# A change to a kernel

A Trainium2 kernel in raw Bass. Each change is traced through the code before it is run; then its result is given, and at the end why.

## The inputs

From the reference program:

~~~python
kernel_name = 'mk_metaformer_d1_conv_nhwc256_r4_6f48cd'
~~~

The reference program's inputs, by name, type and shape:

~~~text
x: float32 [2, 128, 16, 64]
L0_conv_t_norm: float32 [6, 64]
L0_conv_t_Win: float32 [6, 64, 296]
L0_conv_t_cw: float32 [6, 4, 160]
L0_conv_t_cb: float32 [6, 160]
L0_conv_t_dtb: float32 [6, 8]
L0_conv_t_Alog: float32 [6, 8]
L0_conv_t_D: float32 [6, 8]
L0_conv_t_gn: float32 [6, 128]
L0_conv_t_Wout: float32 [6, 128, 64]
L0_conv_b_norm: float32 [6, 64]
L0_conv_b_Win: float32 [6, 64, 296]
L0_conv_b_cw: float32 [6, 4, 160]
L0_conv_b_cb: float32 [6, 160]
L0_conv_b_dtb: float32 [6, 8]
L0_conv_b_Alog: float32 [6, 8]
L0_conv_b_D: float32 [6, 8]
L0_conv_b_gn: float32 [6, 128]
L0_conv_b_Wout: float32 [6, 128, 64]
L0_ffn_gate_w: float32 [64, 16]
L0_ffn_gate_b: float32 [16]
L0_ffn_w1: float32 [16, 64, 128]
L0_ffn_w2: float32 [16, 64, 128]
L0_ffn_w3: float32 [16, 128, 64]
~~~

## The kernel

This version passes the check below. Parts that the changes do not touch are left out, as marked.

~~~python
from contextlib import ExitStack
import concourse.bass as bass
from concourse import mybir
ALU = mybir.AluOpType
ACT = mybir.ActivationFunctionType
AX = mybir.AxisListType
F32 = mybir.dt.float32
BF16 = mybir.dt.bfloat16
P = 128
QUAD = 32
HALF = 64
NBATCH = 2
C = 64
T = 128
BANDS = 16
TOK = T * BANDS
NL = 6
NPASS = 2 * NL
NBLOCK = NBATCH * NPASS
LAST = NBLOCK - 1
NPAIR = 8
DIN = 128
NST = 16
HEADS = 8
HD = DIN // HEADS
DCONV = 4
PADW = DCONV - 1
CONVD = DIN + 2 * NST
PROJ = 2 * DIN + 2 * NST + HEADS
E = 16
# ... lines 31 to 36 stand in the diff
R_TGT = NPART * HEADS
R_HIGH = QUAD
R_SEQ = R_HIGH + NPART * HEADS
R_TOK = HALF
LL, LH, HH = range(3)
BLOCKS = ((LL, LH, HH), (LL, HH))
EM_SLOTS = 4
RING = 4
# ... lines 45 to 48 left out
class Turns:
    def __init__(self):
        self.turn, self.next, self.count = {}, 0, [0] * RING
    def take(self, *key):
        self.turn[key] = (self.next, self.count[self.next])
# ... lines 54 to 59 left out
    def one(self, name, n, c=0):
        if n < NBLOCK:
            self.take(name, n, c)
    def two(self, name, n, c=0):
        if n < NBLOCK:
            self.take(name, n, c, 0)
            self.take(name, n, c, 1)
# ... lines 67 to 69 left out
                self.take(name, n, j)
def ring_turns():
    t = Turns()
# ... lines 73 to 90 stand in the diff
        t.seg(k, 3)
        t.seg(k, 4)
        if k == LAST:
            t.two("back", k)
        t.one("mean", n, 1)
# ... lines 96 to 115 left out
def build(nc, a, out):
    with ExitStack() as ctx:
        def sb(name, shape, dt=F32):
            return ctx.enter_context(nc.sbuf_tensor(name, shape, dt))
        def sem(name):
            return ctx.enter_context(nc.semaphore(name))
        turn, ring_total = ring_turns()
        ring = [ctx.enter_context(nc.psum_tensor(f"ring{i}", [P, CK], F32)) for i in range(RING)]
# ... lines 124 to 131 stand in the diff
        lows = sb("lows", [P, P])
        mean64 = sb("mean64", [P, P])
        ones64 = sb("ones64", [P, HALF])
        eps6 = sb("eps6", [P, 1])
        eps5 = sb("eps5", [P, 1])
        rtmpl = sb("rtmpl", [P, 3, HEADS, HALF], BF16)
# ... lines 138 to 148 left out
        x_t = sb("x_t", [P, TOK])
# ... lines 150 to 157 left out
        bc = [sb(f"bc{u}", [P, CK]) for u in range(2)]
# ... lines 159 to 168 left out
        rt = sb("rt", [P, 3, HEADS, NPAIR, HALF], BF16)
# ... lines 170 to 178 left out
        stat2 = sb("stat2", [P, NJ * 2])
        s_ld = [sem(f"x{b}_loaded") for b in range(NBATCH)]
        s_const = sem("constants_made")
        s_rep = sem("constants_copied")
        s_wld = [sem(f"weights{u}_loaded") for u in range(2)]
        s_wp = sem("weights_prepared")
# ... lines 185 to 192 stand in the diff
        s_dtf, s_dtv, s_dtn, s_dte, s_dtl, s_dt, s_dta = (sem(n) for n in (
            "dt_copied", "dt_biased", "dt_minus_abs", "dt_exp", "dt_log1p", "dt_ready", "dta_ready"))
        s_cum, s_hi, s_rest, s_mid, s_lo, s_lt = (sem(n) for n in (
            "cum_done", "cum_hi", "cum_rest", "cum_mid", "cum_lo", "cum_rows_ready"))
        s_xs, s_bc, s_zs = sem("xs_ready"), sem("bc_ready"), sem("zs_ready")
        s_cm = sem("c_rows_placed")
        s_cross = sem("residual_crossed")
        s_rt = sem("target_rows_placed")
        s_gram = sem("gram_copied")
        s_xt, s_xdt, s_w, s_y, s_yf, s_yg, s_ysq = (sem(n) for n in (
            "x_turned", "xdt_ready", "weighed", "y_ready", "y_bank_read", "y_gated", "y_squared"))
        s_o, s_lnr, s_r, s_on, s_x = (sem(n) for n in ("o_ready", "log_var", "r_ready", "o_normed", "x_updated"))
        sq = zs[0]
        x2 = xs[0]
        HE = E // 2
        def by_expert(ap):
            return ap.rearrange("p (e h) -> p e h", e=HE)
        w1s = [by_expert(xsq[:].rearrange("p a t -> p (a t)")), by_expert(rstd[:].rearrange("p a t -> p (a t)"))]
        w2s = [by_expert(t[:].rearrange("p a t -> p (a t)")[:, 0:HE * HID]) for t in (h_t, h_b)]
# ... lines 212 to 223 stand in the diff
                                  for i in range(4))
        mparts = gsf[:, 4 * NJ * E:4 * NJ * E + HJ * NPART * QUAD // 2].bitcast(BF16).rearrange(
            "p (j k) -> p j k", j=HJ)
        target = x_b[:, 0:TOK // 2].bitcast(BF16).rearrange("p (e t) -> p e t", e=E)
# ... lines 228 to 234 stand in the diff
        s_bt2, s_x1, s_gate, s_mix, s_prob = (sem(n) for n in (
            "conv_transposed", "x1_ready", "gate_ready", "mix_step", "prob_exp"))
        s_sel, s_gt, s_gc = (sem(n) for n in ("selectors_made", "mix_transposed", "mix_rows_copied"))
# ... lines 238 to 244 stand in the diff
        names = ("t", "b")
        def of_batch(t, n):
            return t[:, TOK // 2 * (n % 2):TOK // 2 * (n % 2 + 1)]
        def x_chunk(n, c):
            if kind(n) == 0:
                return of_batch(x_t, n)[:, CK * c:CK * (c + 1)].rearrange("p (v t) -> p v t", v=4)
# ... lines 251 to 259 left out
        def conv_in(n, half, k, first, count):
            rows = slice(HALF * half, HALF * (half + 1))
# ... lines 262 to 297 left out
        def _(sp):
# ... lines 299 to 301 left out
            def weights_in(g):
# ... lines 303 to 310 left out
                for d in range(2):
                    rows = slice(HALF * d, HALF * (d + 1))
# ... lines 313 to 343 left out
            def target_rows(n):
# ... lines 345 to 348 left out
                for blk in BLOCKS[kind(n)]:
                    rows = slice(0, R_TGT) if blk == LL else slice(R_HIGH, R_HIGH + R_TGT)
# ... lines 351 to 355 left out
            def gate_in():
                sp.wait_ge(s_const, n_const[4])
                for b in range(2):
                    sp.dma_start(gate_w[C * b:C * b + C, b, :], a["gate_w"]).then_inc(s_gw, 16)
                sp.dma_start(gate_b[:], a["gate_b"].partition_broadcast(P)).then_inc(s_gw, 16)
                sp.dma_start(w3s[:], a["w3"].rearrange("e h c -> h e c")).then_inc(s_gw, 16)
# ... lines 362 to 367 left out
            sp.wait_ge(s_rep, 12)
# ... lines 369 to 379 left out
                    target_rows(n)
            for c in range(2):
                q, count = turn["mean", LAST, c]
# ... lines 383 to 393 stand in the diff
                for half in range(2):
                    sp.dma_start(token_rows(out, q // 2, half, 4 * (q % 2), 4), x_in[:, 4 * q:4 * q + 4, half, :]
                                 ).then_inc(s_out, 16)
            sp.wait_ge(s_out, 16 * 2 * NCK)
        @block.gpsimd
        def _(pool):
            made = [0]
            def const(ins):
                made[0] += 1
                ins.then_inc(s_const, 1)
                pool.wait_ge(s_const, made[0])
            def select(ap, pattern, base, mult, op, fill):
                const(pool.affine_select(out=ap, in_=ap, compare_op=op, fill=fill, base=base, pattern=pattern,
                                         channel_multiplier=mult))
# ... lines 408 to 427 left out
            def parts_ones(s):
                const(pool.memset(parts[s][:], 0.0))
                for ab in range(2):
                    rows = slice(HALF * ab, HALF * (ab + 1))
# ... lines 432 to 479 left out
            select(tri[1][:], [[1, P]], 0, -1, ALU.is_ge, 0.0)
            select(tri[1][:].rearrange("p (a v) -> p a v", v=BANDS), [[-BANDS, P // BANDS], [0, BANDS]], 0, 1,
                   ALU.is_ge, 0.0)
            parts_ones(1)
            for ab in range(2):
                v = parts[1][HALF * ab:HALF * (ab + 1), :, R_SEQ:R_SEQ + 4]
# ... lines 486 to 491 stand in the diff
            n_const[4] = made[0]
            weights_made(1)
            def square_y(k, c):
# ... lines 495 to 498 left out
                pool.tensor_tensor(out=ysq[c % 2][:], in0=yg[c % 2][:], in1=yg[c % 2][:], op=ALU.mult
                                   ).then_inc(s_ysq, 1)
            def add_x(k, c):
                pool.wait_ge(s_on, 4 * k + c + 1)
                if kind(k) == 0 and c == 0:
# ... lines 504 to 526 stand in the diff
                add_x(k, 1)
                square_y(k, 2)
# ... lines 529 to 534 left out
        def _(pe):
            pe.wait_ge(s_const, N_FIRST)
# ... lines 537 to 540 left out
            def to_features(done, tiles, b, into):
                for j in range(NJ // 2):
                    t = pe.transpose(bank[into + j // 4][:, P * (j % 4):P * (j % 4) + P], tiles(NJ // 2 * b + j), ident[:])
                    if j % 4 == 3:
                        t.then_inc(done, 1)
            pe.wait_ge(s_ln1, LN_STEPS)
            to_features(s_tp, lambda j: sq[:, P * j:P * j + P], 0, 4)
            def take(*key):
                q, count = turn[key]
                if count:
                    pe.wait_ge(s_read[q], count)
# ... lines 552 to 565 left out
            def gate(b, o):
                for j in range(HJ):
                    mm = pe.matmul(o[:, 2 * E * j:2 * E * (j + 1)], x2[:, P * (HJ * b + j):P * (HJ * b + j + 1)],
# ... lines 569 to 583 left out
            def second_back(half):
                pe.wait_ge(s_x, 4 * NBLOCK)
                pe.wait_ge(s_on, 4 * NBLOCK)
                if half:
                    pe.wait_ge(s_x1, half)
                four_turned(oss, x_t, HJ + 4 * half).then_inc(s_bt2, 1)
            def second_features(half):
                pe.wait_ge(s_ln1, 4 * LN_STEPS)
                pe.wait_ge(s_x0, NCK + half)
                four_turned(oss, sq, HJ + 4 * half).then_inc(s_tp, 1)
# ... lines 594 to 600 left out
            def mean(n, c):
                pe.wait_ge(s_xsq, 2 * n + c + 1)
                o = take("mean", n, c)
                filled(pe.matmul(o, mean64[:], xsq[:, c, :], start=True, stop=True), "mean", n, c)
            def project_dt(n):
# ... lines 606 to 609 left out
                for j in range(4):
                    for half in range(2):
                        rows = slice(HALF * half, HALF * (half + 1))
                        mm = pe.matmul(o[half][QUAD * j:QUAD * (j + 1), 0:2 * T], wdt[u][rows, :],
# ... lines 614 to 624 left out
            def sum_dt(n):
                pe.wait_ge(s_dta, n + 1)
                o = take("cum", n, 0)
                mm = pe.matmul(o[:, 0:P], tri[kind(n)][:], dta[:], start=True, stop=(kind(n) == 1),
                               skip_group_check=True)
                if kind(n) == 0:
                    mm = pe.matmul(o[:, 0:P].rearrange("p (i a h) -> p i a h", a=2, h=HEADS)[:, :, 1, :], lows[:],
# ... lines 632 to 634 left out
            def turn_parts(n):
                pe.wait_ge(s_lo, n + 1)
                o = take("parts", n, 0).bitcast(BF16)
                for i in range(NPAIR):
                    tr = pe.transpose(o[0:HALF, P * i:P * (i + 1)], parts[kind(n)][:, i, :], identb[:])
                filled(tr, "parts", n, 0)
            def project_x(n, c):
                u = pass_of(n) % 2
                o = [take("x", n, c, half) for half in range(2)]
                for k in range(DCONV):
                    for half in range(2):
                        rows = slice(HALF * half, HALF * (half + 1))
                        mm = pe.matmul(o[half], wt[u][rows, k, 0:DIN], conv_in(n, half, k, 4 * c, 4),
                                       start=(k == 0), stop=(k == DCONV - 1))
                        if k == DCONV - 1:
                            filled(mm, "x", n, c, half)
            def project_z(n, c):
                u = pass_of(n) % 2
                o = [take("z", n, c, half) for half in range(2)]
                for half in range(2):
                    rows = slice(HALF * half, HALF * (half + 1))
                    mm = pe.matmul(o[half], win[u][rows, 0:DIN], conv_in(n, half, PADW, 4 * c, 4),
# ... lines 657 to 661 left out
            def project_bc(n):
                u = pass_of(n) % 2
                o = [take("bc", n, 0, half) for half in range(2)]
                for k in range(DCONV):
                    for j in range(4):
                        for half in range(2):
                            rows = slice(HALF * half, HALF * (half + 1))
                            mm = pe.matmul(o[half][QUAD * j:QUAD * (j + 1), 0:2 * T], wt[u][rows, k, DIN:CONVD],
                                           conv_in(n, half, k, 2 * j, 2), start=(k == 0), stop=(k == DCONV - 1))
                            if k == DCONV - 1 and j == 3:
                                filled(mm, "bc", n, 0, half)
            def gram(n):
# ... lines 674 to 676 left out
                for u in range(2):
                    at = (wide + HALF) * u
                    for half in range(2):
                        lo, hi = (0, wide) if half == 0 else (wide, wide + HALF)
                        for ab in range(2):
                            for j in range(4):
                                rows = slice(QUAD * j, QUAD * j + NST)
                                b, c = (pair_of(t[n % 2][rows, :], u) for t in (bc, cm))
                                mm = pe.matmul(o[j][HALF * ab:HALF * (ab + 1), at + lo:at + hi], b[:, half, ab, :],
# ... lines 686 to 697 left out
            def decays(n, i):
# ... lines 699 to 701 left out
                for blk in BLOCKS[kind(n)]:
                    o = take("seg", n, i, blk)
                    for ab in range(2):
                        mm = pe.matmul(o[HALF * ab:HALF * (ab + 1), :].rearrange("p (h t) -> p h t", h=HEADS),
                                       lt[:, n % 2, ab, i, :], rt[:, blk, :, i, :], start=True, stop=True)
                    filled(mm, "seg", n, i, blk)
            def mix_states(k, i):
# ... lines 709 to 716 left out
                for first in (0, 1):
                    lo, hi = (0, wide) if first == 0 else (wide, wide + HALF)
                    to = at + (HALF if first else 0)
                    for r in range(2):
                        for q in range(HEADS // 2):
                            for ab in range(2):
                                rows = slice(HALF * ab, HALF * (ab + 1))
                                mm = pe.matmul(ybank[QUAD * q:QUAD * (q + 1), ab, to:to + hi - lo],
# ... lines 725 to 727 left out
                mm.then_inc(s_y, 1)
            def project_out(k, c):
# ... lines 730 to 736 left out
                for half in range(2):
                    mm = pe.matmul(oss[HALF * half:HALF * (half + 1), 2 * T:4 * T], ones64[:],
                                   out_half(k, ysq[c % 2][:], half), start=True, stop=True)
                mm.then_inc(s_o, 1)
            pe.wait_ge(s_const, n_const[0])
# ... lines 742 to 764 stand in the diff
                turn_x(k, 1)
                if k:
# ... lines 767 to 818 left out
            project_out(LAST, 3)
            first_mix()
            read("mixt", LAST, 0)
            for q in range(RING):
                pe.wait_ge(s_read[q], ring_total[q])
# ... lines 824 to 830 stand in the diff
                if k == 2 * E:
                    pe.wait_ge(s_gc, 1)
                pe.matmul(bank[4 + k % 2][:], target[0:NPART * QUAD, k % E, :],
                          cum_t[0:NPART * QUAD, 4 * (k // E):4 * (k // E) + 4, :].rearrange("k j t -> k (j t)"),
                          start=True, stop=True).then_inc(s_gb, 1)
            def experts_in(k):
                e, cols = k % E, slice(CK * (k // E), CK * (k // E) + CK)
                for b in range(2):
                    rows = slice(C * b, C * b + C)
                    if k:
                        pe.wait_ge(s_sil, 2 * k - 1 + b)
                    pe.matmul(bank[2 * b][:], w1s[e // HE][rows, e % HE, :], x2[rows, cols], start=True, stop=True).then_inc(s_h1, 1)
                pe.wait_ge(s_xm, k + 1)
                for b in range(2):
                    rows = slice(C * b, C * b + C)
                    if k:
                        pe.wait_ge(s_hid, 2 * k - 1 + b)
                    pe.matmul(bank[2 * b + 1][:], w2s[e // HE][rows, e % HE, :], xm[k % 2][rows, :],
                              start=True, stop=True).then_inc(s_h2, 1)
            def expert_out(k):
                e, q = k % E, k // E
                pe.wait_ge(s_hid, 2 * k + 2)
# ... lines 853 to 859 stand in the diff
                pe.wait_ge(s_oc2, q + 1)
                if q == 0:
                    pe.wait_ge(s_mix, MIX_STEPS + 1)
# ... lines 863 to 866 left out
                for t in range(4):
                    tr = pe.transpose(bank[7][:, P * t:P * (t + 1)], moe[:, P * t:P * (t + 1)], ident[:])
# ... lines 869 to 890 stand in the diff
        def _(act):
            def norm_squares(k):
                tok = slice(TOK // 2 * (k % 2), TOK // 2 * (k % 2 + 1))
                act.wait_ge(s_ln1, LN_STEPS * k + 3)
                act.activation(x2[:, tok], sq[:, tok], ACT.Square).then_inc(s_ln1, 1)
            def norm_roots(k, eps):
                at = slice(NJ * (k % 2), NJ * (k % 2 + 1))
                act.wait_ge(s_ln1, LN_STEPS * k + 5)
                act.activation(stat2[:, at], stat2[:, at], ACT.Ln, bias=eps[:], scale=1.0 / C).then_inc(s_ln1, 1)
                act.wait_ge(s_ln1, LN_STEPS * k + 6)
                act.activation(stat2[:, at], stat2[:, at], ACT.Exp, scale=-0.5).then_inc(s_ln1, 1)
            act.preload_act_table_set("natural_log_exp_and_others")
            act.wait_ge(s_const, N_FIRST)
            norm_squares(0)
            norm_roots(0, eps6)
            def filled(*key):
                q, count = turn[key]
                act.wait_ge(s_full[q], count + 1)
                return ring[q][:]
            def emptied(ins, *key):
                ins.then_inc(s_read[turn[key][0]], 1)
            def square_x(n, c):
# ... lines 913 to 919 stand in the diff
                act.activation(in_chunk(n, xsq[:, c, :]), x_chunk(n, c), ACT.Square).then_inc(s_xsq, 1)
            def rstd_of(n, c):
                o = filled("mean", n, c)
                if n >= 1:
                    act.wait_ge(s_h, 2 * (n - 1) + c + 1)
                act.activation(rstd[:, c, :], o, ACT.Ln, bias=eps6[:]).then_inc(s_read[turn["mean", n, c][0]], 1)
                act.wait_ge(s_read[turn["mean", n, c][0]], turn["mean", n, c][1] + 1)
                act.activation(rstd[:, c, :], rstd[:, c, :], ACT.Exp, scale=-0.5).then_inc(s_rstd, 1)
            def copy_dt(n):
                for half in range(2):
                    o = filled("dt", n, 0, half)
                    if n >= 1 and half == 0:
                        q, count = turn["dt_turned", n - 1, 0]
                        act.wait_ge(s_full[q], count + 1)
                    act.activation(by_half(dtf[:], half, 0, 2), in_half(o[:, 0:2 * T]), ACT.Copy
                                   ).then_inc(s_read[turn["dt", n, 0, half][0]], 1)
                q, count = turn["dt", n, 0, 1]
                act.wait_ge(s_read[q], count + 1)
                act.nop().then_inc(s_dtf, 2)
            def softplus(n):
                act.wait_ge(s_dtn, n + 1)
                act.activation(dte[:], dtn[:], ACT.Exp).then_inc(s_dte, 1)
                act.wait_ge(s_dte, n + 1)
                act.activation(dte[:], dte[:], ACT.Ln, bias=1.0).then_inc(s_dtl, 1)
            def exp_a(g):
                u = g % 2
                act.wait_ge(s_wld[u], 16 * N_WLD * (g // 2 + 1))
                act.activation(head[u][:, 1, :], head[u][:, 1, :], ACT.Exp).then_inc(s_ea, 1)
# ... lines 948 to 975 left out
            def silu_z(n, c):
# ... lines 977 to 980 left out
                if c == 1:
                    q, count = turn["z", n, c, 1]
                    act.wait_ge(s_read[q], count + 1)
                    act.nop().then_inc(s_zs, 1)
            def silu_bc(n):
# ... lines 986 to 993 left out
                act.wait_ge(s_read[q], count + 1)
                act.nop().then_inc(s_bc, 2)
            def copy_gram(n):
                w = HALF * len(BLOCKS[kind(n)])
                for j in range(4):
                    o = filled("gram", n, j)
                    if n >= 2:
                        act.wait_ge(s_w, NPAIR * (n - 2) + 2 * j + 2)
                    emptied(act.activation(gs[n % 2][:, 2 * j:2 * j + 2, 0:w], o[:, 0:2 * w].rearrange(
                        "p (u t) -> p u t", u=2), ACT.Copy), "gram", n, j)
                    q, count = turn["gram", n, j]
                    act.wait_ge(s_read[q], count + 1)
                    act.nop().then_inc(s_gram, 1)
            def first_x2():
# ... lines 1008 to 1038 stand in the diff
                if k:
                    inverse_root(k - 1, 3)
                exps(k, 2)
                exps(k, 3)
# ... lines 1043 to 1052 stand in the diff
                exps(k, 6)
                inverse_root(k, 0)
                exps(k, 7)
                if k == LAST:
# ... lines 1057 to 1076 left out
                if more:
                    copy_gram(n)
                if n + 1 < NBLOCK:
                    rstd_of(n + 1, 0)
# ... lines 1081 to 1087 stand in the diff
            emptied(act.activation(cum_t[0:NPART * QUAD, 0:HJ, :].rearrange("p j t -> p (j t)"),
                                   o.bitcast(BF16)[0:NPART * QUAD, :], ACT.Copy), "mixt", LAST, 0)
            def second_cum():
                act.wait_ge(s_gt, 1)
                act.activation(cum_t[0:NPART * QUAD, HJ:, :].rearrange("p j t -> p (j t)"),
                               oss[:].bitcast(BF16)[0:NPART * QUAD, :], ACT.Copy).then_inc(s_gc, 1)
            def copy_sum(q):
                act.wait_ge(s_eo, E * (q + 1))
                if q:
                    act.wait_ge(s_ot, q)
                act.activation(moe, bank[6][:], ACT.Copy).then_inc(s_oc2, 1)
            for k in range(NCK * E):
                for b in range(2):
                    act.wait_ge(s_h1, 2 * k + b + 1)
                    if k >= 2:
                        act.wait_ge(s_hid, 2 * k - 3 + b)
                    act.activation(sil[k % 2][b], bank[2 * b][:], ACT.Silu).then_inc(s_sil, 1)
                if k % E == 0 and k:
                    copy_sum(k // E - 1)
                if k == 5:
                    norm_squares(3)
                if k == 7:
# ... lines 1110 to 1118 stand in the diff
            copy_sum(NCK - 1)
        @block.vector
        def _(dve):
            tm = sq[:].rearrange("p (t c) -> p t c", c=C)
# ... lines 1123 to 1129 left out
            def center(k):
                x, d, d2, st, st2 = norm_parts(k)
                dve.tensor_reduce(st, x, AX.X, ALU.add).then_inc(s_ln1, 1)
                dve.wait_ge(s_ln1, LN_STEPS * k + 1)
                dve.tensor_scalar(st, st, 1.0 / C, None, ALU.mult).then_inc(s_ln1, 1)
                dve.wait_ge(s_ln1, LN_STEPS * k + 2)
                dve.tensor_tensor(d, x, spread(st, C), ALU.subtract).then_inc(s_ln1, 1)
            def sum_squares(k):
                x, d, d2, st, st2 = norm_parts(k)
                dve.wait_ge(s_ln1, LN_STEPS * k + 4)
                dve.tensor_reduce(st2, d2, AX.X, ALU.add).then_inc(s_ln1, 1)
# ... lines 1141 to 1144 left out
            def from_banks(k, into, dst):
                for c in range(2):
                    at = CK * (2 * (k % 2) + c)
                    dve.wait_ge(s_tp, 2 * k + c + 1)
                    dve.tensor_copy(dst[:, at:at + CK], bank[into + c][:]).then_inc(s_x0, 1)
# ... lines 1150 to 1158 left out
            def h_of(n, c):
                dve.wait_ge(s_rstd, 2 * n + c + 1)
                if n >= 1:
                    dve.wait_ge(s_pdone, n)
                dve.tensor_tensor(h_chunk(n, c), x_chunk(n, c), in_chunk(n, rstd[:, c, :]), ALU.mult).then_inc(s_h, 1)
# ... lines 1164 to 1235 left out
            def add_skip(k, c):
                m = 4 * k + c
                dve.wait_ge(s_y, 2 * m + 2)
                for ab in range(2):
                    ins = dve.scalar_tensor_tensor(
# ... lines 1241 to 1253 left out
            def norm_out(k, c):
                m = 4 * k + c
                dve.wait_ge(s_r, m + 1)
                if m >= 2:
                    dve.wait_ge(s_x, m - 1)
                dve.tensor_tensor(on[c % 2][:], oss[:, 0:2 * T], rr[c % 2][:], ALU.mult).then_inc(s_on, 1)
            def x_columns(c):
                return x_in[:].rearrange("p j b c -> p (j b c)")[:, CK * c:CK * (c + 1)]
            def first_sum():
                for half in range(2):
                    o = filled("back", LAST, 0, half)
                    v = x_columns(half)
                    dve.tensor_tensor(v, o, v, ALU.add).then_inc(s_read[turn["back", LAST, 0, half][0]], 1)
                for half in range(2):
                    q, count = turn["back", LAST, 0, half]
                    dve.wait_ge(s_read[q], count + 1)
            def second_sum(half):
                dve.wait_ge(s_bt2, half + 1)
                v = x_columns(2 + half)
                dve.tensor_tensor(v, oss[:], v, ALU.add).then_inc(s_x1, 1)
                if half:
                    dve.wait_ge(s_x1, 2)
            def second_x2(half):
                dve.wait_ge(s_tp, NCK + half + 1)
                dve.tensor_copy(x2[:, CK * (2 + half):CK * (3 + half)], oss[:]).then_inc(s_x0, 1)
            made2 = [0]
            def mixed(ins):
                made2[0] += 1
                ins.then_inc(s_mix, 1)
# ... lines 1283 to 1288 stand in the diff
                mixed(dve.tensor_reduce(top[0][:], prob, AX.X, ALU.max))
                mixed(dve.tensor_tensor(prob, prob, over_e(top[0]), ALU.subtract))
            def first_logits():
                logits(filled("gate", LAST, 0))
                dve.nop().then_inc(s_read[turn["gate", LAST, 0][0]], 1)
# ... lines 1294 to 1324 stand in the diff
                left = work.rearrange("p (j b) e -> p j (b e)", b=2)
                def mix_part(i):
                    return mparts[:, :, QUAD * i:QUAD * (i + 1)]
                mixed(dve.tensor_copy(mix_part(0), mixv))
                mixed(dve.tensor_tensor(left, mixv, mix_part(0), ALU.subtract))
# ... lines 1330 to 1336 left out
            dve.wait_ge(s_const, n_const[1])
            for u in range(2):
                dve.memset(lt[0:HALF, u], 0.0).then_inc(s_rep, 1)
                dve.tensor_copy(lt[R_TOK:P, u].rearrange("p a i t -> p (a i) t"), tok1h[R_TOK:P, 0:HALF].rearrange(
                    "p (o t) -> p o t", o=1).to_broadcast([HALF, 2 * NPAIR, HALF])).then_inc(s_rep, 1)
            sum_squares(1)
# ... lines 1343 to 1356 stand in the diff
                n = k + 1
# ... lines 1358 to 1366 stand in the diff
                weigh(k, 1)
                weigh(k, 2)
                add_skip(k, 0)
                weigh(k, 3)
                if k == LAST:
# ... lines 1372 to 1403 left out
                if more:
                    norm_out(k, 2)
                add_skip(k, 3)
# ... lines 1407 to 1419 stand in the diff
            def add_sum(q):
                dve.wait_ge(s_ot, q + 1)
                v = x_in[:, 4 * q:4 * q + 4, :, :].rearrange("p j b c -> p (j b c)")
                dve.tensor_tensor(v, bank[7][:], v, ALU.add).then_inc(s_acc, 1)
            def weigh_x(k):
# ... lines 1425 to 1427 left out
                dve.tensor_tensor(xm[k % 2], x2[:, CK * (k // E):CK * (k // E) + CK], bank[4 + k % 2][:],
                                  ALU.mult).then_inc(s_xm, 1)
            weigh_x(0)
            for k in range(NCK * E):
                if k + 1 < NCK * E:
                    weigh_x(k + 1)
# ... lines 1434 to 1442 stand in the diff
                    second_sum(k - 1)
                if k == 4:
                    center(3)
                if k == 6:
                    sum_squares(3)
                if k == 8:
                    divide(3)
                if k in (9, 10):
# ... lines 1451 to 1467 stand in the diff
                for n in ("norm", "Win", "cw", "cb", "dtb", "Alog", "D", "gn", "Wout")] + [
    f"L0_ffn_{n}" for n in ("gate_w", "gate_b", "w1", "w2", "w3")]
# ... lines 1470 to 1485 left out
~~~

## The check

Each version is built for the chip and then run in the instruction-level simulator with its race detector on. The run must end, and the outputs must be finite and agree with the reference within bounds. A version can fail by a data race, a semaphore race, a deadlock, NaN or inf, wrong values, a read of memory that it has not written, or a refusal by the build. The simulator fills memory that was never written with NaN and refuses most reads of bytes that still belong to an earlier tile. The race detector takes semaphore waits and drains, with what follows from them, as order. Queue order serves between TensorE's matmuls and transposes, except in the row-tile case below; on another engine it does not order a compute instruction's write after an earlier compute instruction's read, whatever the distance. It also counts as data races, when nothing orders them, two engines on one PSUM bank and 32-partition quadrant, reads included; two matmuls from different row tiles of one tiling mode into one bank and quadrant; and two Pool instructions in which different Q7 cores both read or both write the same 16 partitions, the cores being counted from each operand's start partition. A wait on an engine's compute instruction covers its earlier compute instructions. Most reads of SBUF or PSUM bytes last written under another tensor's name are refused, padding included.

## Change 1, to the kernel above

~~~diff
--- before.py
+++ after.py
@@ -31,6 +31,7 @@
 HID = 128
 NPART = 3
 FAR = -30000.0
+LOWEST = -3.0e38
 CK = 512
 NCK = TOK // CK
 NJ = NBATCH * HALF // 8
@@ -73,18 +74,19 @@
     t.one("mean", 0, 0)
     t.one("mean", 0, 1)
     t.two("dt", 0)
+    for half in range(2):
+        t.turn["bc", 0, 0, half] = (RING + half, 0)
     t.one("dt_turned", 0)
-    t.two("bc", 0)
+    t.two("x", 0, 0)
     t.one("cum", 0)
-    t.two("x", 0, 0)
+    t.two("x", 0, 1)
     t.one("parts", 0)
-    t.two("x", 0, 1)
     t.two("z", 0, 0)
     t.two("z", 0, 1)
-    t.one("mean", 1, 0)
     t.four("gram", 0)
     t.seg(0, 0)
     t.seg(0, 1)
+    t.one("mean", 1, 0)
     for k in range(NBLOCK):
         n = k + 1
         t.seg(k, 2)
@@ -124,8 +126,7 @@
         xtb = ctx.enter_context(nc.psum_tensor("xtb", [P, CK], F32))
         ybank = ctx.enter_context(nc.psum_tensor("ybank", [P, 2, CK], F32))
         oss = ctx.enter_context(nc.psum_tensor("oss", [P, CK], F32))
-        def rbank(*key):
-            return ring[turn[key][0]]
+        ring += [ybank[:, 1, :], oss]
         ident = sb("ident", [P, P])
         identb = sb("identb", [P, P], BF16)
         tri = [sb("tri_time", [P, P]), sb("tri_bands", [P, P])]
@@ -185,8 +186,8 @@
         s_wstep = sem("weight_step")
         s_ea = sem("exp_a_log")
         s_ln1, s_tp, s_x0 = sem("norm_step"), sem("norm_transposed"), sem("x0_ready")
-        s_full = [sem(f"ring{i}_filled") for i in range(RING)]
-        s_read = [sem(f"ring{i}_read") for i in range(RING)]
+        s_full = [sem(f"ring{i}_filled") for i in range(RING + 2)]
+        s_read = [sem(f"ring{i}_read") for i in range(RING + 2)]
         s_xsq, s_ms, s_lnx, s_rstd, s_h = (sem(n) for n in (
             "x_squared", "x_mean_square", "x_log", "rstd_ready", "h_ready"))
         s_pdt, s_pdone = sem("dt_projected"), sem("block_projected")
@@ -212,12 +213,13 @@
         w3s = sb("w3s", [P, E, C])
         emf = em[:].rearrange("p a b c -> p (a b c)")
         sil = [[emf[:, CK * (2 * k + b):CK * (2 * k + b + 1)] for b in range(2)] for k in range(2)]
-        hidden = [[emf[:, CK * (4 + 2 * k + b):CK * (5 + 2 * k + b)] for b in range(2)] for k in range(2)]
+        hidden = [[emf[:, CK * (4 + 2 * k + b):CK * (5 + 2 * k + b)] for b in range(2)] for k in range(3)]
         moe = bc[0][:]
-        xm = [emf[:, CK * k:CK * (k + 1)] for k in (8, 9)]
+        xm = [emf[:, CK * k:CK * (k + 1)] for k in (10, 11)]
         gate_w = sb("gate_w", [P, 2, E])
         gate_b = sb("gate_b", [P, E])
         rank = sb("rank", [P, E])
+        chosen = sb("chosen", [P, E, 2], BF16)
         HJ = NJ // 2
         gsf = gs[0][:].rearrange("p a b -> p (a b)")
         prob, hot1, hot2, work = (gsf[:, NJ * E * i:NJ * E * (i + 1)].rearrange("p (t e) -> p t e", e=E)
@@ -228,7 +230,7 @@
         cum_t = lt[:].rearrange("p u a i t -> p (u a i t)").rearrange("p (j t) -> p j t", t=P)
         mix = sb("mix", [P, HJ, 2, E])
         top = [sb(f"top{i}", [P, NJ]) for i in range(4)]
-        MIX_STEPS = 28
+        MIX_STEPS = 22
         LN_STEPS = 8
         s_out = sem("out_stored")
         s_ew, s_gw = sem("expert_weights_loaded"), sem("gate_weights_loaded")
@@ -238,7 +240,7 @@
         s_xm, s_h1, s_h2, s_gb, s_sil, s_hid, s_eo, s_oc2, s_ot, s_acc = (sem(n) for n in (
             "x_weighted", "h1_ready", "h2_ready", "mix_spread", "silu_done", "hidden_ready", "expert_out",
             "sum_copied", "sum_transposed", "accumulated"))
-        bank = ring + [xtb, ybank[:, 0, :], ybank[:, 1, :], oss]
+        bank = ring[:RING] + [xtb, ybank[:, 0, :], ybank[:, 1, :], oss]
         N_FIRST = 7
         n_const = [0] * 5
         N_WLD = 22
@@ -383,11 +385,13 @@
                 sp.wait_ge(s_full[q], count + 1)
             sp.wait_ge(s_h, 2 * NBLOCK)
             sp.wait_ge(s_pdone, NBLOCK)
-            for b in range(2):
-                rows = slice(C * b, C * b + C)
-                for hi in range(2):
-                    es = slice(HE * hi, HE * (hi + 1))
+            for hi in range(2):
+                es = slice(HE * hi, HE * (hi + 1))
+                for b in range(2):
+                    rows = slice(C * b, C * b + C)
+                    sp.wait_ge(s_w, NPAIR * LAST + 4 * hi + 2 * b + 1)
                     sp.dma_start(w1s[hi][rows], a["w1"][es].rearrange("e c h -> c e h")).then_inc(s_ew, 16)
+                    sp.wait_ge(s_w, NPAIR * LAST + 4 * hi + 2 * b + 2)
                     sp.dma_start(w2s[hi][rows], a["w2"][es].rearrange("e c h -> c e h")).then_inc(s_ew, 16)
             for q in range(NCK):
                 sp.wait_ge(s_acc, q + 1)
@@ -486,6 +490,10 @@
                 const(pool.memset(v, 1.0))
                 select(v, [[0, NPAIR], [-BANDS, 4]], 0, 1, ALU.is_ge, 0.0)
                 select(v, [[0, NPAIR], [BANDS, 4]], BANDS - 1, -1, ALU.is_ge, 0.0)
+            const(pool.memset(chosen[:], 0.0))
+            for r in range(NPART):
+                v = chosen[QUAD * r:QUAD * (r + 1)]
+                select(v, [[-1, E], [-E, 2]], 0, 1, ALU.not_equal, 1.0)
             const(pool.memset(gate_w[:], 0.0))
             const(pool.iota(rank[:], pattern=[[-1, E]], base=E, channel_multiplier=0,
                             allow_small_or_imprecise_dtypes=True))
@@ -504,23 +512,9 @@
                     pool.wait_ge(s_cross, 64 * (2 * (k // 4) + k % 2 + 1))
                 pool.tensor_tensor(out=couple_to(k, c), in0=in_couple(k, on[c % 2][:]), in1=couple_from(k, c),
                                    op=ALU.add).then_inc(s_x, 1)
-            def selectors():
-                made_sel = [0]
-                def selector(ins):
-                    made_sel[0] += 1
-                    ins.then_inc(s_sel, 1)
-                    pool.wait_ge(s_sel, made_sel[0])
-                pool.wait_ge(s_x, 4 * LAST)
-                selector(pool.memset(target, 0.0))
-                for r in range(NPART):
-                    v = target[QUAD * r:QUAD * (r + 1)].rearrange("p e (b c) -> p e b c", b=2)
-                    selector(pool.affine_select(out=v, in_=v, compare_op=ALU.not_equal, fill=1.0, base=0,
-                                                pattern=[[-1, E], [-E, 2], [0, C]], channel_multiplier=1))
             for k in range(NBLOCK):
                 if k:
                     add_x(k - 1, 3)
-                if k == LAST:
-                    selectors()
                 square_y(k, 0)
                 add_x(k, 0)
                 square_y(k, 1)
@@ -742,23 +736,24 @@
             mean(0, 0)
             mean(0, 1)
             project_dt(0)
+            project_bc(0)
             turn_dt(0)
-            project_bc(0)
+            project_x(0, 0)
             sum_dt(0)
-            project_x(0, 0)
+            project_x(0, 1)
+            turn_parts(0)
             pe.wait_ge(s_ln1, 2 * LN_STEPS)
-            to_features(s_tp, lambda j: sq[:, P * j:P * j + P], 1, 6)
-            turn_parts(0)
-            project_x(0, 1)
+            pe.wait_ge(s_x0, 2)
+            to_features(s_tp, lambda j: sq[:, P * j:P * j + P], 1, 4)
             project_z(0, 0)
             project_z(0, 1)
-            mean(1, 0)
             gram(0)
             pe.wait_ge(s_x0, NCK)
             turn_x(0, 0)
             pe.wait_ge(s_rep, 12)
             decays(0, 0)
             decays(0, 1)
+            mean(1, 0)
             for k in range(NBLOCK):
                 n = k + 1
                 more = n < NBLOCK
@@ -824,7 +819,7 @@
             pe.wait_ge(s_xdt, 4 * NBLOCK)
             pe.wait_ge(s_yf, 4 * NBLOCK)
             pe.wait_ge(s_ew, 16 * 8)
-            pe.wait_ge(s_sel, 1 + NPART)
+            pe.wait_ge(s_sel, 2)
             def spread_mix(k):
                 if k >= 2:
                     pe.wait_ge(s_xm, k - 1)
@@ -853,7 +848,7 @@
                 if e == 0 and q:
                     pe.wait_ge(s_oc2, q)
                 for b in range(2):
-                    mm = pe.matmul(bank[6][C * b:C * (b + 1), :], w3s[:, e, :], hidden[k % 2][b],
+                    mm = pe.matmul(bank[6][C * b:C * (b + 1), :], w3s[:, e, :], hidden[k % 3][b],
                                    start=(e == 0), stop=(e == E - 1), skip_group_check=True)
                 mm.then_inc(s_eo, 1)
             def sum_to_tokens(q):
@@ -869,22 +864,28 @@
                 tr.then_inc(s_ot, 1)
             spread_mix(0)
             spread_mix(1)
-            for k in range(NCK * E):
+            experts_in(0)
+            spread_mix(2)
+            for k in range(1, NCK * E - 1, 2):
                 experts_in(k)
-                if k:
-                    expert_out(k - 1)
-                if k + 2 < NCK * E:
-                    spread_mix(k + 2)
+                for later in (k + 2, k + 3):
+                    if later < NCK * E:
+                        spread_mix(later)
+                experts_in(k + 1)
+                expert_out(k - 1)
+                expert_out(k)
                 if k % E == 1 and k > E:
                     sum_to_tokens(k // E - 1)
-                if k in (1, 2):
-                    second_back(k - 1)
-                if k in (9, 10):
-                    second_features(k - 9)
-                if k == 11:
+                if k in (1, 3):
+                    second_back((k - 1) // 2)
+                if k in (9, 11):
+                    second_features((k - 9) // 2)
+                if k == 13:
                     second_gate()
-                if k == 28:
+                if k == 29:
                     second_mix()
+            experts_in(NCK * E - 1)
+            expert_out(NCK * E - 2)
             expert_out(NCK * E - 1)
             sum_to_tokens(NCK - 1)
         @block.scalar
@@ -913,7 +914,7 @@
                 if n >= 2:
                     act.wait_ge(s_x, 4 * (n - 2) + 2 * c + 2)
                 else:
-                    act.wait_ge(s_x0, 2 * (n + 1))
+                    act.wait_ge(s_x0, 2 * n + c + 1)
                 if n >= 1:
                     q, count = turn["mean", n - 1, c]
                     act.wait_ge(s_full[q], count + 1)
@@ -1008,31 +1009,37 @@
                 for half in range(2):
                     o = filled("feat", LAST, 0, half)
                     emptied(act.activation(x2[:, CK * half:CK * (half + 1)], o, ACT.Copy), "feat", LAST, 0, half)
-            def exp_prob(b):
-                act.wait_ge(s_mix, MIX_STEPS * b + 3)
-                act.activation(prob, prob, ACT.Exp).then_inc(s_prob, 1)
+            def selectors(half):
+                act.wait_ge(s_x, 4 * LAST)
+                es = slice(HE * half, HE * (half + 1))
+                act.activation(target[0:NPART * QUAD, es].rearrange("p e (b c) -> p (e b) c", b=2),
+                               chosen[0:NPART * QUAD, es].rearrange("p e (b o) -> p (e b) o", o=1).to_broadcast(
+                                   [NPART * QUAD, 2 * HE, C]), ACT.Copy).then_inc(s_sel, 1)
+            def exp_second(b):
+                act.wait_ge(s_mix, MIX_STEPS * b + 8)
+                act.activation(top[1][:], top[1][:], ACT.Exp).then_inc(s_prob, 1)
             square_x(0, 0)
             square_x(0, 1)
             rstd_of(0, 0)
             rstd_of(0, 1)
+            copy_dt(0)
+            exp_a(0)
             norm_squares(1)
             norm_roots(1, eps6)
-            copy_dt(0)
-            exp_a(0)
             softplus(0)
             act.preload_act_table_set("silu_and_others")
             silu_bc(0)
             silu_x(0, 0)
-            square_x(1, 0)
             silu_x(0, 1)
             silu_z(0, 0)
+            square_x(1, 0)
             silu_z(0, 1)
             act.preload_act_table_set("natural_log_exp_and_others")
-            rstd_of(1, 0)
-            exp_a(1)
             copy_gram(0)
             exps(0, 0)
             exps(0, 1)
+            rstd_of(1, 0)
+            exp_a(1)
             for k in range(NBLOCK):
                 n = k + 1
                 more = n < NBLOCK
@@ -1043,10 +1050,13 @@
                 if more:
                     square_x(n, 1)
                 exps(k, 4)
+                if k == LAST:
+                    selectors(0)
                 if more:
                     rstd_of(n, 1)
                 exps(k, 5)
                 if k == LAST:
+                    selectors(1)
                     norm_squares(2)
                 if more:
                     copy_dt(n)
@@ -1081,7 +1091,7 @@
                 if more:
                     exps(n, 0)
                     exps(n, 1)
-            exp_prob(0)
+            exp_second(0)
             inverse_root(LAST, 3)
             act.preload_act_table_set("silu_and_others")
             o = filled("mixt", LAST, 0)
@@ -1110,9 +1120,9 @@
                     act.preload_act_table_set("natural_log_exp_and_others")
                     norm_roots(3, eps5)
                     act.preload_act_table_set("silu_and_others")
-                if k == 13:
+                if k == 16:
                     act.preload_act_table_set("natural_log_exp_and_others")
-                    exp_prob(1)
+                    exp_second(1)
                     act.preload_act_table_set("silu_and_others")
                 if k == 28:
                     second_cum()
@@ -1283,6 +1293,7 @@
                 dve.wait_ge(s_mix, made2[0])
             def over_e(t):
                 return t[:].rearrange("p (t o) -> p t o", o=1).to_broadcast([P, NJ, E])
+            rk = rank[:].rearrange("p (o e) -> p o e", o=1).to_broadcast([P, NJ, E])
             def logits(o):
                 mixed(dve.tensor_tensor(prob, o[:, 0:NJ * E].rearrange("p (t e) -> p t e", e=E),
                                         gate_b[:].rearrange("p (o e) -> p o e", o=1).to_broadcast([P, NJ, E]), ALU.add))
@@ -1294,31 +1305,25 @@
             def second_logits():
                 dve.wait_ge(s_gate, 1)
                 logits(oss)
-            def softmax():
+            def largest():
+                mixed(dve.scalar_tensor_tensor(out=hot1, in0=prob, scalar=0.0, in1=rk, op0=ALU.is_equal, op1=ALU.mult))
+                mixed(dve.tensor_reduce(top[2][:], hot1, AX.X, ALU.max))
+                mixed(dve.tensor_tensor(hot1, hot1, over_e(top[2]), ALU.is_equal))
+                mixed(dve.scalar_tensor_tensor(out=work, in0=hot1, scalar=LOWEST, in1=prob, op0=ALU.mult, op1=ALU.add))
+            def second_largest():
+                mixed(dve.tensor_reduce(top[1][:], work, AX.X, ALU.max))
+                mixed(dve.tensor_tensor(hot2, work, over_e(top[1]), ALU.is_equal))
+                mixed(dve.tensor_tensor(hot2, hot2, rk, ALU.mult))
+                mixed(dve.tensor_reduce(top[2][:], hot2, AX.X, ALU.max))
+                mixed(dve.tensor_tensor(hot2, hot2, over_e(top[2]), ALU.is_equal))
+            def share_picks():
                 dve.wait_ge(s_prob, 1 + made2[0] // MIX_STEPS)
-                mixed(dve.tensor_reduce(top[0][:], prob, AX.X, ALU.add))
-                mixed(dve.reciprocal(top[1][:], top[0][:]))
-                mixed(dve.tensor_tensor(prob, prob, over_e(top[1]), ALU.mult))
-            def largest(i):
-                hot, src = ((hot1, prob), (hot2, work))[i]
-                if i == 1:
-                    mixed(dve.scalar_tensor_tensor(out=work, in0=hot1, scalar=-2.0, in1=prob, op0=ALU.mult,
-                                                   op1=ALU.add))
-                mixed(dve.tensor_reduce(top[i][:], src, AX.X, ALU.max))
-                mixed(dve.tensor_tensor(hot, src, over_e(top[i]), ALU.is_equal))
-            def pick(i):
-                hot = (hot1, hot2)[i]
-                rk = rank[:].rearrange("p (o e) -> p o e", o=1).to_broadcast([P, NJ, E])
-                mixed(dve.tensor_tensor(hot, hot, rk, ALU.mult))
-                mixed(dve.tensor_reduce(top[2][:], hot, AX.X, ALU.max))
-                mixed(dve.tensor_tensor(hot, hot, over_e(top[2]), ALU.is_equal))
-            def share_picks():
-                mixed(dve.tensor_tensor(top[2][:], top[0][:], top[1][:], ALU.add))
-                mixed(dve.reciprocal(top[3][:], top[2][:]))
+                mixed(dve.tensor_scalar(top[2][:], top[1][:], 1.0, None, ALU.add))
+                mixed(dve.reciprocal(top[0][:], top[2][:]))
+                mixed(dve.tensor_tensor(top[1][:], top[1][:], top[0][:], ALU.mult))
             def weigh_picks():
-                for i, hot in enumerate((hot1, hot2)):
-                    mixed(dve.tensor_tensor(top[i][:], top[i][:], top[3][:], ALU.mult))
-                    mixed(dve.tensor_tensor(hot, hot, over_e(top[i]), ALU.mult))
+                mixed(dve.tensor_tensor(hot1, hot1, over_e(top[0]), ALU.mult))
+                mixed(dve.tensor_tensor(hot2, hot2, over_e(top[1]), ALU.mult))
                 mixed(dve.tensor_tensor(mix[:].rearrange("p j b e -> p (j b) e"), hot1, hot2, ALU.add))
             def split_mix():
                 mixv = mix[:].rearrange("p j b e -> p j (b e)")
@@ -1343,14 +1348,17 @@
             bias_dt(0)
             divide(1)
             finish_dt(0)
+            def templates(first, last):
+                for i in range(first, last):
+                    dve.tensor_copy(rt[:, :, :, i, :].rearrange("p b h t -> p (b h) t"),
+                                    rtmpl[:].rearrange("p b h t -> p (b h) t")).then_inc(s_rep, 1)
+            dve.wait_ge(s_const, n_const[2])
+            templates(0, 2)
             split_cum(0)
-            dve.wait_ge(s_const, n_const[2])
-            for i in range(NPAIR):
-                dve.tensor_copy(rt[:, :, :, i, :].rearrange("p b h t -> p (b h) t"),
-                                rtmpl[:].rearrange("p b h t -> p (b h) t")).then_inc(s_rep, 1)
+            templates(2, NPAIR)
             dve.wait_ge(s_rep, 4)
             rows_of_cum(0)
-            from_banks(1, 6, x_t)
+            from_banks(1, 4, x_t)
             dve.wait_ge(s_const, n_const[3])
             x_dt(0, 0)
             for k in range(NBLOCK):
@@ -1358,9 +1366,11 @@
                 more = n < NBLOCK
                 if k == 1:
                     dve.wait_ge(s_const, n_const[4])
-                if more:
+                if k and more:
                     h_of(n, 0)
                 weigh(k, 0)
+                if k == 0:
+                    h_of(1, 0)
                 x_dt(k, 1)
                 if k:
                     norm_out(k - 1, 3)
@@ -1407,13 +1417,10 @@
                 gate_y(k, 3)
                 if more:
                     x_dt(n, 0)
-            softmax()
+            largest()
             norm_out(LAST, 2)
-            largest(0)
-            pick(0)
-            largest(1)
+            second_largest()
             norm_out(LAST, 3)
-            pick(1)
             share_picks()
             weigh_picks()
             split_mix()
@@ -1434,9 +1441,9 @@
                 for b in range(2):
                     dve.wait_ge(s_sil, 2 * k + b + 1)
                     dve.wait_ge(s_h2, 2 * k + b + 1)
-                    if k >= 2:
-                        dve.wait_ge(s_eo, k - 1)
-                    dve.tensor_tensor(hidden[k % 2][b], sil[k % 2][b], bank[2 * b + 1][:], ALU.mult).then_inc(s_hid, 1)
+                    if k >= 3:
+                        dve.wait_ge(s_eo, k - 2)
+                    dve.tensor_tensor(hidden[k % 3][b], sil[k % 2][b], bank[2 * b + 1][:], ALU.mult).then_inc(s_hid, 1)
                 if k % E == 2 and k > E:
                     add_sum(k // E - 1)
                 if k in (1, 2):
@@ -1451,17 +1458,15 @@
                     second_x2(k - 9)
                 if k == 12:
                     second_logits()
-                if k == 14:
-                    softmax()
-                if k in (16, 19):
-                    largest((k - 16) // 3)
-                if k in (17, 20):
-                    pick((k - 17) // 3)
+                if k == 13:
+                    largest()
+                if k == 15:
+                    second_largest()
+                if k == 19:
+                    share_picks()
                 if k == 21:
-                    share_picks()
-                if k == 22:
                     weigh_picks()
-                if k == 24:
+                if k == 23:
                     split_mix()
             add_sum(NCK - 1)
 _INS = ["x"] + [f"L0_conv_{k}_{n}" for k in ("t", "b")
~~~

### Trace

1. The diff, in order.
- `LOWEST = -3.0e38` is added.
- Ring turns: `bc` of block 0 moves to slots 4 and 5, and cum, x, parts and `mean(1, 0)` move.
- `ring += [ybank[:, 1, :], oss]`; `s_full` and `s_read` get 6 entries.
- `hidden` gets 3 slots (emf 4..9), `xm` moves to emf 10 and 11, `chosen` is new, and `MIX_STEPS` becomes 22.
- Sync: expert weight loads are reordered and wait on `s_w`.
- Pool fills `chosen`; Pool's `selectors` is removed.
- TensorE: a new prologue, and the expert loop goes in pairs.
- ScalarE: new prologue order, `selectors(half)`, `exp_second`, and `square_x` waits.
- VectorE: templates are split, `from_banks(1, 4, ...)`, `h_of(1, 0)` moves, the top-2 selection is rewritten, hidden waits change, and second-half steps are rescheduled.

2. Ring turns of block 0. Means take 0, 1; dt 2, 3; dt_turned 0; x(0,0) 1, 2; cum 3; x(0,1) 0, 1; parts 2; z 3, 0 and 1, 2; gram 3, 0, 1, 2; seg(0,0) 3, 0, 1; seg(0,1) 2, 3, 0; mean(1,0) 1. TensorE issues in the same order. `bc` has count 0 in slots 4 and 5, so it needs no earlier reader. `silu_bc` reads those banks before gram, and the first ybank product follows gram. That closes.

3. Could transposes of batch 1 overwrite live data in banks 4 and 5? `pe.wait_ge(s_x0, 2)` covers both `from_banks` copies of batch 0. `turn_x(0, 0)` waits `s_x0` at `NCK` = 4, after the batch 1 copies. This is ordered.

4. Does the new ScalarE prologue cycle? `copy_dt(0)` comes before `norm_squares(1)`; VectorE has `sum_squares(1)`, then `bias_dt(0)`, then `divide(1)`. `sum_squares(1)` needs only `norm_squares(1)`, which needs `center(1)`. `softplus(0)` needs `bias_dt`, already reachable. No cycle shows in the printed lines.

5. `chosen`: a memset and three selects, each waited for by Pool. Value p − e − 16b is replaced by 1 where it is zero. ScalarE copies [96, 16, 64] twice into `target`, after `s_x` ≥ 92. Pool's constants precede its `s_x` increments, so the write is covered. `inverse_root(22, 3)` is issued before `selectors(0)`, so Pool can reach 92. TensorE waits `s_sel` ≥ 2, matching two increments.

6. Mix steps. `logits` makes 3 (sum, max, subtract), agreeing with the old `exp_prob` wait of +3. `largest` makes 4: hot1 = 4, top[2] = 5, hot1 = 6, work = 7. `second_largest` makes 5: top[1] max = 8, hot2 is_equal = 9, product = 10, max = 11, equal = 12. `share_picks` makes 3, `weigh_picks` 3. The old total of 28 less 24 leaves 4 for `split_mix`; 15 + 3 + 4 = 22. The constant agrees. The `s_prob` wait is 1 + 12//22 = 1, then 1 + 34//22 = 2.

7. Who touches `top[1]` around step 8? ScalarE: `act.wait_ge(s_mix, MIX_STEPS * b + 8)`, then `act.activation(top[1][:], top[1][:], ACT.Exp)`. This waits for the reduce that writes `top[1]` and overwrites it. VectorE passes its own wait on 8 and issues `mixed(dve.tensor_tensor(hot2, work, over_e(top[1]), ALU.is_equal))`, step 9, which reads `top[1]`. Is there an order between the ScalarE write and this read? ScalarE would need `s_mix` ≥ 9, or VectorE would need `s_prob` before step 9. VectorE waits `s_prob` only in `share_picks`, after step 12. For b = 0 ScalarE waits at 8 while step 9 runs; for b = 1 it waits at 30 while step 31 reads. Neither pair is ordered. The Trainium skill's overview says engines run in parallel and synchronize only through semaphores. This SBUF read and write of the same bytes on two engines are therefore unordered on every schedule.

8. Is the arithmetic otherwise sound? The maximum entry of `prob` is exactly 0, rank runs 16..1, and work becomes about −3.0e38 there, finite. 1/(1+e) and e/(1+e) are the normalized top-2 weights. Values are right if the read of `top[1]` comes before the exp.

9. Expert pairs. TensorE issues spread 0, 1, in 0, spread 2. Body k=1: in 1, spread 3, 4, in 2, out 0, out 1, `second_back(0)`. VectorE trip 1 has `weigh_x(2)`, hidden(1), then `second_sum(0)` waiting `s_bt2` ≥ 1; that is reached.

10. VectorE trip 2: `weigh_x(3)` makes `s_xm` 4, hidden(2) runs, then `second_sum(1)` waits `s_bt2` ≥ 2. TensorE body k=3: in 3, `spread_mix(5)` waits `s_xm` ≥ 4, and `spread_mix(6)` waits `s_xm` ≥ 5. The fifth increment is `weigh_x(4)`, at the start of VectorE trip 3. `second_back(1)` stands later in body k=3. VectorE waits for TensorE's `second_back(1)`, and TensorE waits for `weigh_x(4)`. This is a cycle. The pair `second_x2(1)` at trip 10 and `second_features(1)` after body 11 has the same shape.

11. Remaining places. `hidden[k % 3]` waits `s_eo` ≥ k − 2, the finished reader of k − 3. Sums at k = 17, 33 and 49 keep their places, and `MIX_STEPS + 1` = 23 still covers the read of `oss` in `second_logits`. The size line of `em` and the body of `weigh` are left out.

12. Weighing. Two faults stand. The unordered pair on `top[1]` occurs at `exp_second(0)`, before the expert loop starts; the cycle is reached only at the fourth expert. Both are certain on every schedule, and the race detector meets the `top[1]` pair earlier in the run. The forecast is a data race on `top[1]` between ScalarE's in-place exp and VectorE's is_equal, with the deadlock behind it as the alternative.

Verdict before the run: it fails with a data race (chance of passing: 2 in 100).

### Result

The version failed with a data race.

~~~text
RaceCondition: Single-core race (core 0)
WRITE(top1) without proper synchronization with prior op READ(top1) which is DVE instruction #1001, but this WRITE is only synchronized with DVE instructions through #1000.
Prior Instruction I-21539 : DVE TensorTensor wait:S[mix_step]>=8 out=[dt.float32@gs0_set+512:[[1536, 128], [1, 256]]] in=[dt.float32@gs0_set+768:[[1536, 128], [1, 256]], dt.float32@top1_set:[[16, 128], [1, 16], [0, 16]]] op=AluOpType.is_equal  update:S[mix_step]++1
Current Instruction I-18542 : ACT Activation wait:S[mix_step]>=8 out=[dt.float32@top1_set:[[16, 128], [1, 16]]] in=[dt.float32@top1_set:[[16, 128], [1, 16]], 0, 1, 0] func=ActivationFunctionType.Exp  update:S[prob_exp]++1
~~~

## Trying a fix

Step 7 found it: DVE #1001 is the `is_equal` reading `top1`, while the ACT exp waits only for `mix_step` 8, synchronized through #1000. It needs count 9. Step 10's cycles also need mending, as do `second_logits` at 12 and `second_mix` behind `spread_mix(32)`.

~~~diff
--- before.py
+++ after.py
@@ -883,5 +883,5 @@
                 if k == 13:
                     second_gate()
-                if k == 29:
+                if k == 27:
                     second_mix()
             experts_in(NCK * E - 1)
@@ -1017,5 +1017,5 @@
                                    [NPART * QUAD, 2 * HE, C]), ACT.Copy).then_inc(s_sel, 1)
             def exp_second(b):
-                act.wait_ge(s_mix, MIX_STEPS * b + 8)
+                act.wait_ge(s_mix, MIX_STEPS * b + 9)
                 act.activation(top[1][:], top[1][:], ACT.Exp).then_inc(s_prob, 1)
             square_x(0, 0)
@@ -1447,6 +1447,6 @@
                 if k % E == 2 and k > E:
                     add_sum(k // E - 1)
-                if k in (1, 2):
-                    second_sum(k - 1)
+                if k in (1, 3):
+                    second_sum((k - 1) // 2)
                 if k == 4:
                     center(3)
@@ -1455,7 +1455,7 @@
                 if k == 8:
                     divide(3)
-                if k in (9, 10):
-                    second_x2(k - 9)
-                if k == 12:
+                if k in (9, 11):
+                    second_x2((k - 9) // 2)
+                if k == 13:
                     second_logits()
                 if k == 13:
~~~

Counts 9 and 31 follow the last selection read of `top[1]`, and `share_picks` still waits for the exp. VectorE trips 3, 11 and 13 now match the TensorE bodies that feed them. `second_mix` after body 27 lets `second_cum` at 28 raise `s_gc` before `spread_mix(32)` in body 29; `split_mix` at 23 precedes it. The left-out bodies of `second_gate`, `second_mix` and `weigh_x`, and races later in the expert loop that the first stop hid, are the risk. Chance of passing: 80 in 100.

The patched version passed the check.

The run confirms that the whole patch passes the check; it was not run on a chip. The wait at 9 cures the race and gives up the overlap of the exp with step 9's `is_equal`. The four moved calls follow from the printed order, but no run tested any of them alone. That `second_gate` raises `s_gate` and `second_mix` raises `s_gt` rests on left-out lines, which the forecast names only as risk.

## Why change 1 failed

The deciding rule, from the Trainium skill's architecture overview, is that engines run in parallel and synchronize only through semaphores. Before the change the exp also ran in place, on `prob`, but `softmax` waited for `s_prob` before it touched `prob` again.

A chip could be harmed too: where the exp lands first, `work` is compared with exponentiated values and the second pick is lost (not run).

The trace in hindsight. The forecast was right. Step 7 decided it, after step 6's count, which holds. Step 2's order of `silu_bc` before gram rests on left-out lines. The cycle of step 10 stands by the code, but the failing run did not reach it; the patched version lacks it, with `second_sum(1)` at trip 3 and `second_x2(1)` at trip 11. The trace missed two more: `second_logits` at trip 12 against `second_gate` after `spread_mix(16)`, which needs `weigh_x(14)`; and `spread_mix(32)`, which waits for `s_gc` ahead of `second_mix` in body 29. The patched version moves these to trip 13 and body 27.

To carry over. When an in-place step on one engine is moved to a value that another engine also reads, check that the overwrite is ordered after each read that needs the old value, and not merely after the value's producer.
